# A change to a kernel

A Trainium2 kernel in raw Bass. Each change is traced through the code before it is run; then its result is given, and at the end why.

## The inputs

From the reference program:

~~~python
kernel_name = 'mk_gps_d1_gnn_r8_39b3cf'
~~~

The reference program's inputs, by name, type and shape:

~~~text
x: float32 [1250, 512]
src: int32 [20000]
dst: int32 [20000]
L0_gnn_W1: float32 [512, 512]
L0_gnn_b1: float32 [512]
L0_gnn_gamma: float32 [512]
L0_gnn_beta: float32 [512]
L0_gnn_W2: float32 [512, 512]
L0_gnn_b2: float32 [512]
L0_mix_Wq: float32 [512, 512]
L0_mix_bq: float32 [512]
L0_mix_Wk: float32 [512, 512]
L0_mix_bk: float32 [512]
L0_mix_Wv: float32 [512, 512]
L0_mix_bv: float32 [512]
L0_mix_Wo: float32 [512, 512]
L0_mix_bo: float32 [512]
L0_ffn_router_w: float32 [64, 512]
L0_ffn_w1: float32 [256, 512]
L0_ffn_b1: float32 [256]
L0_ffn_w2: float32 [512, 256]
L0_ffn_b2: float32 [512]
~~~

## The kernel

This version passes the check below. Parts that the changes do not touch are left out, as marked.

~~~python
from contextlib import ExitStack
import concourse.bass as bass
from concourse import mybir
F32 = mybir.dt.float32
F32R = mybir.dt.float32r
BF16 = mybir.dt.bfloat16
FP16 = mybir.dt.float16
I32 = mybir.dt.int32
U32 = mybir.dt.uint32
U16 = mybir.dt.uint16
ALU = mybir.AluOpType
ACT = mybir.ActivationFunctionType
AX_X = mybir.AxisListType.X
P = 128
# ... lines 15 to 17 left out
        self.eng, self.sem, self.n = eng, sem, 0
# ... lines 19 to 22 left out
def gps_layer(nc, x, src, dst, W1, b1, gamma, beta, W2, b2, WqT, bq, WkT, bk, WvT, bv, WoT, bo,
              rwT, w1T, fb1, w2T, fb2, out):
    T, D = x.shape
    NB = -(-T // P)
    TP = NB * P
    LAST = T - (NB - 1) * P
    KC = D // P
    H = 8
    DH = D // H
    NPAIR = H // 2
# ... lines 33 to 35 left out
    E = src.shape[0]
    EP = max(p for p in range(1, P + 1) if E % p == 0)
    EC = E // EP
    KR = max(r for r in range(1, P + 1) if EC % r == 0)
    KK = EC // KR
    KCOLS = 8
    HALF = KCOLS // 2
    ZW = 1280
    NKC = EC // KCOLS
    NCOPY = 3
    FILLS = 2
    CSIZE = TP * TP
# ... lines 48 to 56 left out
    key_dram = nc.dram_tensor("key_scratch", [EC, EP], F32, kind="Internal").ap()
    c_dram = [nc.dram_tensor(f"count_scratch{r}", [CSIZE + P, 1], U16, kind="Internal").ap() for r in range(NCOPY)]
    with ExitStack() as ctx:
        def sb(name, shape, dt):
            return ctx.enter_context(nc.sbuf_tensor(name, shape, dt))
        def sem(name):
            return ctx.enter_context(nc.semaphore(name))
# ... lines 64 to 66 left out
        before = sb("before", [P, P], F32)
        iota_f = sb("iota_f", [P, P], F32)
        later = sb("later", [P, P], F32)
        key_pc = sb("key_pc", [P, EC], F32)
        key_off = sb("key_off", [P, EC], F32)
        key_sum = sb("key_sum", [P, EC], F32)
        key_idx = sb("key_idx", [P, EC], I32)
        dump = sb("dump", [P, 1], F32)
        zeros = sb("zeros", [P, ZW], U16)
        key_val = sb("key_val", [P, EC], U16)
# ... lines 77 to 79 left out
        nt_a = sb("nt_a", [P, NB], F32)
        rowsum = sb("rowsum", [P, NG], F32)
        negr = sb("negr", [P, NG], F32)
        negmax = sb("negmax", [P, 2], F32)
        dinv = sb("dinv", [P, NB], F32)
        deg = sb("deg", [P, NB], F32)
        var_c = sb("var_c", [P, NB], F32)
        vecs = sb("vecs", [P, 5 * KC + FC], F32)
        bq_sb, bk_sb, gamma_sb, beta_sb, bv_sb = (vecs[:, r * KC:(r + 1) * KC] for r in range(5))
        fb1_sb = vecs[:, 5 * KC:5 * KC + FC]
        nbias = sb("nbias", [P, NB], F32)
        small = sb("small", [P, 2 * KC], F32)
        top8 = sb("top8", [P, NB, 8], F32)
        idx8 = sb("idx8", [P, NB, 8], U32)
        arena_base = -(-nc.sbuf_base // 64) * 64
        def at(name, kib, shape, dt):
            return nc.alloc_sbuf_tensor_at(name, shape, dt, offset=arena_base + int(kib * KIB))
        H1 = at("H1", 177, [P, NB, D], F32)
        VV = at("VV", 0, [P, H, NB, P], F32R)
        XT = [at("xt_hi", 40, [P, KC, TP], F32R), at("xt_lo", 60, [P, KC, TP], F32R)]
        WH = [[at(f"w{r}_{'hl'[k]}", 80 + 16 * r + 8 * k, [P, KC, D], F32R) for k in range(2)] for r in range(2)]
        WRAW = [at(f"wraw{r}", 112 + 8 * r, [P, KC, D], F32) for r in range(2)]
        X = at("X", 128, [P, NB, D], F32)
        QF = [at(f"qf{r}", 128 + 15 * r, [P, TP], F32) for r in range(2)]
        QH = [at(f"qh{r}", 133 + 15 * r, [P, TP], F32R) for r in range(2)]
# ... lines 105 to 112 stand in the diff
        key_rows = at("key_rows", 150, [KR, KK, EP], F32)
        vec_rows = at("vec_rows", 151, [5 * KC + FC, P], F32)
        QS = [at(f"qs{r}", 0 + 20 * r, [P, 2, TP], F32R) for r in range(2)]
        KS = [at(f"ks{r}", 10 + 20 * r, [P, TP], F32R) for r in range(2)]
        VS = [at(f"vs{r}", 15 + 20 * r, [P, NB, P], F32R) for r in range(2)]
        PT = [[at(f"pt{r}{'hl'[k]}", 40 + 20 * r + 10 * k, [P, NB, 2 * P], F32R) for k in range(2)] for r in range(2)]
        SN = [at(f"sn{r}", 80 + 5 * r, [P, T], F32) for r in range(2)]
        PR = [at(f"pr{r}", 90 + 5 * r, [P, TP], F32) for r in range(2)]
        OP = at("OP", 100, [P, NPAIR, TP], F32)
        OM = at("OM", 120, [P, NPAIR, TP], F32)
        ON = [at("on_hi", 40, [P, NPAIR, TP], F32R), at("on_lo", 60, [P, NPAIR, TP], F32R)]
        WO = [at("wo_hi", 0, [P, KC, D], F32R), at("wo_lo", 8, [P, KC, D], F32R)]
        WO_RAW = at("wo_raw", 140, [P, KC, D], F32)
        head_rows = at("head_rows", 155, [P, D], F32R)
        sums_t = [at("sums_hi", 80, [H, TP], F32R), at("sums_lo", 150, [H, TP], F32R)]
        bo_all = at("bo_all", 75, [P, D], F32)
        XR = at("XR", 120, [P, NB, D], F32)
        ACC = at("ACC", 157, [P, NB, D], F32)
        CT_AT = [16, 21, 26, 31, 85, 90, 95, 140, 145, 150]
        CL_AT = [[120, 122.5, 125], [127.5, 130, 132.5], [85, 87.5, 90], [92.5, 95, 97.5], [135, 137.5, 36]]
        CL = [[at(f"cl{n}_{r}", CL_AT[n][r], [P, TP], U16) for r in range(NCOPY)] for n in range(5)]
        CTR = [at(f"ctr{b}", CT_AT[b], [P, TP], F32R) for b in range(NB)]
        HS = [at("hs_hi", 100, [P, NB, D], F32R), at("hs_lo", 177, [P, NB, D], F32R)]
        W2H = [at("w2_hi", 0, [P, KC, D], F32R), at("w2_lo", 8, [P, KC, D], F32R)]
        dinv_all = at("dinv_all", 36, [P, TP], F32)
# ... lines 138 to 142 left out
        GR = [at("gr_hi", 120, [P, KC, TP], F32R), at("gr_lo", 55, [P, KC, TP], F32R)]
# ... lines 144 to 153 left out
        XN = [at(f"xn{r}", kib, [P, D], F32) for r, kib in enumerate((51, 53, 75, 77))]
        X2T = [at("x2t_hi", 55, [P, KC, TP], F32R), at("x2t_lo", 120, [P, KC, TP], F32R)]
        ones_r = at("ones_r", 79, [33, P], F32R)
        gate = at("gate", 79.5, [P, NB], F32)
        zsum = at("zsum", 79.625, [P, NB], F32)
        l1neg = at("l1neg", 79.75, [P, NB], F32)
        fb2_row = at("fb2_row", 80, [1, D], F32)
        LG = at("LG", 82, [P, NB, NE], F32)
        HF = at("HF", 100, [P, FC, TP], F32)
        HFH = [at("hf_hi", 110, [P, FC, TP], F32R), at("hf_lo", 140, [P, FC, TP], F32R)]
        EL = at("EL", 150, [P, NB, NE], F32)
        MR = at("MR", 152.5, [P, NB, NE], F32)
        PS = ctx.enter_context(nc.psum_tensor("PS", [P, 8, 512], F32))
        ps_flat = PS[:, :, :].rearrange("p a b -> p (a b)")
        const_done = sem("const_done")
        x_pad = sem("x_pad")
        x_in = [sem(f"x_in{b}") for b in range(NB)]
        bias_in = sem("bias_in")
        vec_in = sem("vec_in")
        vec_done = sem("vec_done")
        ln_ready = sem("ln_ready")
        edge_in = sem("edge_in")
        w_in = [sem(f"w_in{n}") for n in range(4)]
        w_hi = sem("w_hi")
        w_lo = sem("w_lo")
# ... lines 179 to 185 stand in the diff
        key_ps = sem("key_ps")
        key_in = sem("key_in")
        krow_in = [sem(f"krow_in{r}") for r in range(2)]
        krow_half_in = [sem(f"krow_half_in{r}") for r in range(2)]
        key_part = sem("key_part")
        key_cmp = sem("key_cmp")
        idx_ready = sem("idx_ready")
        scat_done = [sem(f"scat_done{r}") for r in range(NCOPY)]
        xn_ready = sem("xn_ready")
        xt_ps = sem("xt_ps")
        xt_hi = sem("xt_hi")
        xt_lo = sem("xt_lo")
        v_ps = sem("v_ps")
        v_hi = sem("v_hi")
        v_lo = sem("v_lo")
        v_out = sem("v_out")
        h1_ps = sem("h1_ps")
        h1_done = sem("h1_done")
        qk_ps = sem("qk_ps")
        qk_act = sem("qk_act")
        qk_lo = sem("qk_lo")
        ks_ps = sem("ks_ps")
        ks_read = sem("ks_read")
        qk_out = [sem("qk_out0"), sem("qk_out1")]
# ... lines 210 to 252 left out
        gr_lo = sem("gr_lo")
# ... lines 254 to 257 left out
        h2_b = sem("h2_b")
# ... lines 259 to 264 left out
        x2t_hi = sem("x2t_hi")
        x2t_lo = sem("x2t_lo")
        f_in = sem("f_in")
        f_hi = sem("f_hi")
        f_lo = sem("f_lo")
        lg_ps = sem("lg_ps")
        el_done = sem("el_done")
        mk_done = sem("mk_done")
        ps_pos = sem("ps_pos")
        u_ps = sem("u_ps")
        u_gelu = sem("u_gelu")
        u_hi = sem("u_hi")
        u_lo = sem("u_lo")
        y_ps = sem("y_ps")
        y_done = sem("y_done")
        out_done = sem("out_done")
        block = ctx.enter_context(nc.Block())
        def blk(b):
            return slice(b * P, (b + 1) * P)
        PARTS = [(0, 4), (4, NB)]
        QK_BANK = [n % 4 for n in range(18)] + [4, 5, 7, 3, 4, 5]
        KEY_V = 8
        KEY_QK = [0, 1, 2, 2, 3, 4, 4, 5, 5]
        KEY_LOAD = {1: 2, 2: 3, 4: 4, 5: 5, 6: 6, 7: 7, 8: 8, 9: 9}
# ... lines 289 to 295 stand in the diff
            return ps_flat[:, 3 * 512 + b0 * P:3 * 512 + b1 * P].rearrange("p (b t) -> p b t", b=b1 - b0)
        def row_bcast(v):
            return v.rearrange("(a n) -> a n", a=1).to_broadcast([P, v.shape[0]])
        def w_view(w):
            return w.rearrange("(c p) n -> p c n", p=P)
        @block.sync
        def _(sp):
            def load_x(b):
                n = P if b < NB - 1 else LAST
                if b == NB - 1:
                    sp.wait_ge(x_pad, 1)
                sp.dma_start(X[0:n, b, :], x[b * P:b * P + n, :]).then_inc(x_in[b], 16)
            load_x(0)
            load_x(1)
            sp.dma_start(WRAW[0][:, :, :], w_view(WvT)).then_inc(w_in[0], 16)
            load_x(2)
            load_x(3)
            sp.dma_start(WRAW[1][:, :, :], w_view(W1)).then_inc(w_in[1], 16)
            for b in range(4, NB):
                load_x(b)
            sp.wait_ge(key_made, 1)
            sp.dma_start(key_dram.rearrange("(k r) p -> r k p", r=KR), key_rows[:, :, :]).then_inc(key_out, 16)
            key_flat = key_dram.rearrange("c p -> (c p)")
            def load_keys(n):
                if n >= 2:
                    sp.wait_ge(key_cmp, n - 1)
                rows = key_flat[n * KCOLS * EP:(n + 1) * KCOLS * EP]
                sp.dma_start(krow[n % 2][:, :], row_bcast(rows)).then_inc(krow_in[n % 2], 16)
            sp.wait_ge(key_out, 16)
            load_keys(0)
            load_keys(1)
            def load_weight(r, w):
                sp.wait_ge(w_lo, r + 1)
                sp.dma_start(WRAW[r][:, :, :], w_view(w)).then_inc(w_in[2 + r], 16)
            def load_stack(h, slot, half):
                rows = bass.ds(h * DH, DH)
                part = slice(half * DH, (half + 1) * DH)
                sp.dma_start(QS[slot][part, :, :].bitcast(F32),
                             q_dram[:, rows, :].rearrange("l d t -> d l t")).then_inc(stack_in[slot], 16)
                sp.dma_start(KS[slot][part, :].bitcast(F32), k_dram[half, rows, :]).then_inc(stack_in[slot], 16)
            def load_values(h, slot):
                sp.dma_start(VS[slot][:, :, :].bitcast(F32).rearrange("p b d -> p (b d)"),
                             v_dram[:, bass.ds(h, 1), :].rearrange("p a n -> p (a n)")).then_inc(vs_in[slot], 16)
            for b in range(NB):
                sp.wait_ge(v_lo, b + 1)
                sp.dma_start(v_dram[:, :, blk(b)], VV[:, :, b, :].bitcast(F32)).then_inc(v_out, 16)
                if b in KEY_LOAD:
                    load_keys(KEY_LOAD[b])
                if b == 3:
# ... lines 345 to 351 stand in the diff
                    load_stack(0, 0, 0)
                    load_stack(0, 0, 1)
                    load_values(0, 0)
                sp.wait_ge(qk_lo, NT * (j + 1))
                pr, d = j % NPAIR, (k_dram if j < NPAIR else q_dram)
                sp.dma_start(d[0, blk(pr), :], QH[j % 2][:, :].bitcast(F32)).then_inc(qk_out[j % 2], 16)
                sp.dma_start(d[1, blk(pr), :], QL[j % 2][:, :].bitcast(F32)).then_inc(qk_out[j % 2], 16)
                for n in range(KEY_V + KEY_QK[j] + 2, min(KEY_V + KEY_QK[j + 1] + 2, KEY_FULL)):
# ... lines 360 to 376 stand in the diff
            sp.dma_start(WO_RAW[:, :, :], w_view(WoT)).then_inc(wo_in, 16)
            for p in range(1, NPAIR):
                load_half(4 * p - 2)
                for s in range(2):
                    for half in range(2):
                        sp.wait_ge(s_ready, (p - 1) * (2 * NB) + (s + 1) * NB + 2 * half)
                        load_stack(p * 2 + s, s, half)
                        if (s, half) == (0, 1):
                            load_half(4 * p - 1)
                        if (s, half) == (1, 0) and 4 * p + 1 < 2 * (NKC - KEY_FULL):
                            load_half(4 * p + 1)
                    sp.wait_ge(av_done, (p - 1) * NB + (s + 1) * (NB // 2))
                    load_values(p * 2 + s, s)
                    if s == 0 and 4 * p < 2 * (NKC - KEY_FULL):
                        load_half(4 * p)
            sp.wait_ge(av_done, NG // 2)
            sp.wait_ge(o_sum, NPAIR - 1)
            for r in range(NCOPY):
                sp.wait_ge(scat_done[r], 16 * COPY_OF.count(r))
            for b in range(NB):
                n = CL_SET[b]
                if b == 4:
                    sp.wait_ge(o_sum, NPAIR + NT - 1)
                if n in CL_SET[:b]:
                    former = max(k for k in range(b) if CL_SET[k] == n)
                    sp.wait_ge(ct_ready, former + 1)
                for r in range(NCOPY):
                    sp.dma_start(CL[n][r][:, :],
                                 c_dram[r][b * P * TP:(b + 1) * P * TP, :].rearrange("(p s) a -> p (s a)", p=P)
# ... lines 406 to 408 left out
            sp.dma_start(b2_all[:, :], row_bcast(b2)).then_inc(w2_in, 16)
            sp.dma_start(bo_all[:, :], row_bcast(bo)).then_inc(xr_in, 16)
# ... lines 411 to 419 left out
            for b in range(NB):
                n = P if b < NB - 1 else LAST
                sp.wait_ge(y_done, b + 1)
                sp.dma_start(out[b * P:b * P + n, :], ACC[0:n, b, :]).then_inc(out_done, 16)
            sp.wait_ge(out_done, 16 * NB)
        def one(ap3):
            return ap3.rearrange("p a d -> p (a d)")
        @block.gpsimd
        def _(gp):
            link = Chain(gp, pool)
            nc.gpsimd.memset(X[:, NB - 1, :], 0.0).then_inc(x_pad, 1)
            nc.gpsimd.memset(zeros[:, :], 0.0).then_inc(zeros_set, 1)
            nc.gpsimd.memset(ones_m[:, :], 1.0)
            link(nc.gpsimd.iota(dump[:, :], pattern=[[0, 1]], base=CSIZE, channel_multiplier=1,
                                allow_small_or_imprecise_dtypes=True))
            link(nc.gpsimd.memset(head_ones[:, :], 0.0))
            link(nc.gpsimd.memset(head_ones[0:DH, 0:DH], 1.0))
            link(nc.gpsimd.memset(head_ones[DH:P, DH:P], 1.0))
            nc.gpsimd.memset(ident[:, :], 0.0)
            link(nc.gpsimd.memset(before[:, :], 1.0))
            nc.gpsimd.affine_select(out=ident[:, :], in_=ident[:, :], compare_op=ALU.not_equal, fill=1.0,
                                    base=0, pattern=[[-1, P]], channel_multiplier=1)
            nc.gpsimd.affine_select(out=before[:, :], in_=before[:, :], compare_op=ALU.is_gt, fill=0.0,
                                    base=0, pattern=[[1, P]], channel_multiplier=-1)
# ... lines 444 to 484 stand in the diff
            gp.wait_ge(qk_out[1], 32 * NPAIR)
            link(nc.gpsimd.memset(head_rows[:, :].bitcast(F32), 1.0))
            link(nc.gpsimd.affine_select(out=head_rows[:, :], in_=head_rows[:, :].bitcast(F32), compare_op=ALU.is_ge, fill=0.0,
                                         base=0, pattern=[[1, D]], channel_multiplier=-DH))
            nc.gpsimd.affine_select(out=head_rows[:, :], in_=head_rows[:, :].bitcast(F32), compare_op=ALU.is_ge, fill=0.0,
                                    base=DH - 1, pattern=[[-1, D]], channel_multiplier=DH).then_inc(head_rows_done, 1)
            for c in range(64, EC):
                scatter(c)
            gp.wait_ge(const_done, 1)
            for b in range(NB):
                gp.wait_ge(ct_ready, b + 1)
                nc.gpsimd.tensor_tensor(CTR[b][:, blk(b)], CTR[b][:, blk(b)].bitcast(F32), ident[:, :],
                                        ALU.add).then_inc(ct_self, 1)
            gp.wait_ge(xr_in, 16 * (NB + 1))
            for b in range(NB):
                n = P if b < NB - 1 else LAST
                gp.wait_ge(wo_out, b + 1)
                nc.gpsimd.tensor_tensor(ACC[0:n, b, :], ACC[0:n, b, :], XR[0:n, b, :], ALU.add).then_inc(xr_add, 1)
            for b in range(NB):
                gp.wait_ge(xr_add, b + 1)
                nc.gpsimd.tensor_tensor(ACC[:, b, :], ACC[:, b, :], bo_all[:, :], ALU.add).then_inc(acc_done, 1)
        @block.scalar
        def _(act):
            def xt_high(b):
                act.wait_ge(xt_ps, b + 1)
                nc.scalar.activation(XT[0][:, :, bass.ds(b * P, P)],
                                     PS[:, bass.ds(b % 2, 1), :].rearrange("p a (c t) -> p (a c) t", c=KC),
                                     ACT.Copy).then_inc(xt_hi, 1)
            def v_high(b):
                act.wait_ge(v_ps, b + 1)
                nc.scalar.activation(VV[:, :, b, 0:DH], PS[:, b % 2 + 2, :].rearrange("p (h d) -> p h d", h=H),
                                     ACT.Copy).then_inc(v_hi, 1)
            def x_norm(b):
                act.wait_ge(ln_ready, 1 if b < 4 else 2 if b < 7 else 3)
                nc.scalar.activation(X[:, b, :], X[:, b, :], ACT.Identity, scale=rstd[:, b:b + 1],
                                     bias=nbias[:, b:b + 1]).then_inc(xn_ready, 1)
            def weight_high(n):
                for half in range(2):
                    c = slice(half * KC // 2, (half + 1) * KC // 2)
                    nc.scalar.activation(WH[n % 2][0][:, c, :], WRAW[n % 2][:, c, :], ACT.Copy).then_inc(w_hi, 1)
            act.dma_start(e_dst[:, :, :], dst.rearrange("(k r p) -> r k p", k=KK, p=EP)).then_inc(edge_in, 16)
            act.dma_start(e_src[:, :, :], src.rearrange("(k r p) -> r k p", k=KK, p=EP)).then_inc(edge_in, 16)
            for r, vec in enumerate((bq, bk, gamma, beta, bv, fb1)):
# ... lines 528 to 547 stand in the diff
                weight_high(n + 2)
            act.wait_ge(vec_done, 1)
            act.wait_ge(xn_ready, NB)
            act.wait_ge(xt_ps, NB)
            def exp_step(p, i):
                g = p * (2 * NB) + i
                act.wait_ge(s_neg, g + 1)
                if not (first(p) and i < 2):
                    act.wait_ge(pt_ps, g * 2 - 2)
                nc.scalar.activation(PR[i % 2][:, 0:T], SN[i % 2][:, :], ACT.Exp, scale=-1.0,
                                     bias=negmax[:, i % 2:i % 2 + 1],
                                     accum_out=rowsum[:, bass.ds(g, 1)]).then_inc(p_exp, 1)
            def hi_step(p, i):
                g = p * (2 * NB) + i
                if i % 2 == 0 and not (first(p) and i < 4):
                    act.wait_ge(av_done, p * NB + i // 2 - 1)
                for part, (b0, b1) in enumerate(PARTS):
                    act.wait_ge(pt_ps, g * 2 + (part + 1))
                    nc.scalar.activation(PT[i // 2 % 2][0][:, b0:b1, (i % 2) * P:(i % 2 + 1) * P], pt_banks(b0, b1),
                                         ACT.Copy).then_inc(pt_hi, 1)
            def out_step(p, k):
                a, m = ((OP, OM) if k < NB // 2 else (OM, OP))
                cols = slice((k % (NB // 2)) * 2 * P, (k % (NB // 2) + 1) * 2 * P)
                act.wait_ge(av_done, p * NB + k + 1)
                keep, move = ((slice(0, DH), slice(DH, P)) if k < NB // 2 else (slice(DH, P), slice(0, DH)))
# ... lines 573 to 577 left out
            for j in range(2 * NPAIR):
# ... lines 579 to 586 left out
                for t, (c0, w) in enumerate(TILES):
# ... lines 588 to 590 left out
                    nc.scalar.activation(QH[j % 2][:, c0:c0 + w], PS[:, QK_BANK[n], 0:w], ACT.Relu,
                                         bias=bias).then_inc(qk_act, 1)
# ... lines 593 to 687 left out
            with act.Fori(0, NB) as b:
                act.wait_ge(h2_b, b + 1)
# ... lines 690 to 723 left out
        def _(ve):
# ... lines 725 to 763 left out
            def compare_keys(n):
                ve.wait_ge(krow_in[n % 2], 16 * (n // 2 + 1))
                for i in range(KCOLS):
                    c = n * KCOLS + i
                    last = V.scalar_tensor_tensor(key_eq[0:EP, i, :], krow[n % 2][0:EP, i * EP:(i + 1) * EP],
                                                  key_pc[0:EP, c:c + 1], later[0:EP, 0:EP], ALU.is_equal, ALU.mult,
                                                  accum_out=key_sum[0:EP, c:c + 1])
                last.then_inc(key_cmp, 1)
                ve.wait_ge(key_cmp, n + 1)
                index_keys(n)
            def index_keys(n):
                if n + 1 in IDX_CHUNKS:
                    c = slice(IDX_CHUNKS[IDX_CHUNKS.index(n + 1) - 1] * KCOLS, (n + 1) * KCOLS)
                    link(V.scalar_tensor_tensor(key_off[0:EP, c], key_sum[0:EP, c], 200.0, key_off[0:EP, c],
                                                ALU.is_lt, ALU.mult))
                    V.tensor_copy(key_val[0:EP, c], key_sum[0:EP, c])
                    V.tensor_scalar(key_idx[0:EP, c], key_off[0:EP, c], dump[0:EP, :], None,
# ... lines 781 to 808 left out
            link(V.tensor_copy(key_pc[0:EP, :], PS[0:EP, 7, 0:EC]))
            V.tensor_copy(vecs[:, :], PS[:, 7, EC:EC + 5 * KC + FC]).then_inc(vec_done, 1)
            link(V.tensor_scalar(key_off[0:EP, :], key_pc[0:EP, :], dump[0:EP, :], None, ALU.subtract))
# ... lines 812 to 823 left out
                    ln_factors(7, NB)
                elif b == 2:
                    compare_keys(1)
                elif b == NB - 2:
                    weight_low(2)
                    compare_keys(b - 2)
                elif b > 3:
                    compare_keys(b - 2)
            weight_low(3)
            def first(p):
                return type(p) is int and p == 0
            def neg_step(p, i):
                g = p * (2 * NB) + i
                ve.wait_ge(s_ready, g + 1)
                if not (first(p) and i < 2):
                    ve.wait_ge(p_exp, g - 1)
                V.tensor_scalar(SN[i % 2][:, :], ps_flat[:, 0:T], negr[:, bass.ds(g, 1)], None, ALU.mult, ALU.min,
                                accum_out=negmax[:, i % 2:i % 2 + 1]).then_inc(s_neg, 1)
            def divisors():
                ve.wait_ge(ks_ps, 1)
                link(V.tensor_scalar(negr[:, :], PS[:, 6, 0:NG], EPS_K, None, ALU.add))
                link(V.reciprocal(negr[:, :], negr[:, :]))
                link(V.tensor_scalar(negr[:, :], negr[:, :], -1.0, None, ALU.mult))
            for j in range(2 * NPAIR):
# ... lines 848 to 856 stand in the diff
                for n in range(KEY_V + KEY_QK[j], KEY_V + KEY_QK[j + 1]):
                    compare_keys(n)
            for s in range(2):
                V.memset(PR[s][:, T:TP], 0.0).then_inc(p_pad, 1)
            def lo_step(p, i):
                g = p * (2 * NB) + i
                q = slice((i % 2) * P, (i % 2 + 1) * P)
                for part, (b0, b1) in enumerate(PARTS):
                    ve.wait_ge(pt_hi, g * 2 + (part + 1))
                    V.tensor_tensor(PT[i // 2 % 2][1][:, b0:b1, q], pt_banks(b0, b1),
                                    PT[i // 2 % 2][0][:, b0:b1, q].bitcast(F32), ALU.subtract).then_inc(pt_lo, 1)
            def pair_sum(p):
                ve.wait_ge(o_out, NB * p + NB)
                V.tensor_tensor(one(OP[:, bass.ds(p, 1), :]), one(OP[:, bass.ds(p, 1), :]), one(OM[:, bass.ds(p, 1), :]),
                                ALU.add).then_inc(o_sum, 1)
            def compare_late(k):
                n, i = k // HALF, k % HALF
                c = KEY_FULL * KCOLS + k
                if i == 0:
                    ve.wait_ge(krow_half_in[n % 2], 16 * (n // 2 + 1))
                    if n > 0:
                        ve.wait_ge(key_part, n)
                cmp = V.scalar_tensor_tensor(key_half[0:EP, i, :], krow_half[n % 2][0:EP, i * EP:(i + 1) * EP],
                                             key_pc[0:EP, c:c + 1], later[0:EP, 0:EP], ALU.is_equal, ALU.mult,
                                             accum_out=key_sum[0:EP, c:c + 1])
                if i == HALF - 1:
                    cmp.then_inc(key_part, 1)
            def att_steps(p):
                for i in range(0 if p > 0 else 2, 2 * NB):
                    neg_step(p, i)
                    k = 4 * HALF * p + i - 4
                    if 4 <= i and k < EC - KEY_FULL * KCOLS:
                        compare_late(k)
                        if k % KCOLS == KCOLS - 1:
                            ve.wait_ge(key_part, 2 * (k // KCOLS + 1))
                            index_keys(KEY_FULL + k // KCOLS)
# ... lines 893 to 961 left out
            def add_copies(b):
                c = CL[CL_SET[b]]
                ve.wait_ge(ct_in[CL_SET[b]], 16 * NCOPY * CL_SET[:b + 1].count(CL_SET[b]))
# ... lines 965 to 1009 left out
            def relu_low(c):
                ve.wait_ge(gr_relu, c + 1)
                V.tensor_tensor(GR[1][:, c, :], G[:, c, :], GR[0][:, c, :].bitcast(F32), ALU.subtract).then_inc(gr_lo, 1)
# ... lines 1013 to 1023 left out
            def h2_bias(b):
                ve.wait_ge(h2_ps, b + 1)
                V.tensor_tensor(one(ht[:, bass.ds(b % 2, 1), :]), one(PS[:, bass.ds((b + 4) % 8, 1), :]), b2_all[:, :],
                                ALU.add).then_inc(h2_b, 1)
# ... lines 1028 to 1053 left out
            def x2t_low(b):
                ve.wait_ge(x2t_hi, b + 1)
                V.tensor_tensor(X2T[1][:, :, blk(b)], PS[:, 2 + b % 2, :].rearrange("p (c t) -> p c t", c=KC),
                                X2T[0][:, :, blk(b)].bitcast(F32), ALU.subtract).then_inc(x2t_lo, 1)
            def layernorm_2(b0, b1):
                layernorm(b0, b1, lambda b: ACC[:, b, :], lambda b: XN[b % 4][:, :],
                          lambda b: ve.wait_ge(x2t_ps, b - 3) if b >= 4 else None,
                          lambda b: ve.wait_ge(x2_done, b + 1), xn2_ready)
            def hidden_low(t):
                c0, w = TILES[t]
                for f in range(FC):
                    ve.wait_ge(u_hi, FC * t + f + 1)
                    V.tensor_tensor(HFH[1][:, f, c0:c0 + w], HF[:, f, c0:c0 + w], HFH[0][:, f, c0:c0 + w].bitcast(F32),
                                    ALU.subtract).then_inc(u_lo, 1)
            ve.wait_ge(f_lo, 5)
            ve.wait_ge(acc_done, NB)
            for b in range(4):
                x2_add(b)
            layernorm_2(0, 4)
            x2_add(4)
            x2_add(5)
            x2t_low(0)
            x2t_low(1)
            x2_add(6)
            x2t_low(2)
            x2t_low(3)
            x2_add(7)
# ... lines 1081 to 1088 stand in the diff
            def route(b0, b1, bank):
                n = b1 - b0
                ve.wait_ge(lg_ps, b1)
                lg = ps_flat[:, bank * 512:bank * 512 + n * 2 * NE].rearrange("p (b e) -> p b e", e=2 * NE)
                link(V.tensor_copy(LG[:, b0:b1, :], lg[:, :, 0:NE]))
                link(V.tensor_tensor(LG[:, b0:b1, :], LG[:, b0:b1, :], lg[:, :, NE:2 * NE], ALU.add))
                for b in range(b0, b1):
                    last = V.max(top8[:, b, :], LG[:, b, :])
                link(last)
                for b in range(b0, b1):
                    last = V.max_index(idx8[:, b, :], top8[:, b, :], LG[:, b, :])
                link(last)
                V.tensor_scalar(l1neg[:, b0:b1], top8[:, b0:b1, 0], -1.0, None, ALU.mult)
                link(V.tensor_copy(idxf[:, b0:b1, :], idx8[:, b0:b1, :]))
                V.tensor_tensor(MK[:, b0:b1, :], cols.to_broadcast([P, n, NE]),
                                idxf[:, b0:b1, 0:1].to_broadcast([P, n, NE]), ALU.is_equal)
                link(V.tensor_tensor(EL[:, b0:b1, :], cols.to_broadcast([P, n, NE]),
                                     idxf[:, b0:b1, 1:2].to_broadcast([P, n, NE]), ALU.is_equal))
                link(V.tensor_tensor(MK[:, b0:b1, :], MK[:, b0:b1, :], EL[:, b0:b1, :], ALU.add))
                for b in range(max(b0, 1), b1):
                    last = V.tensor_tensor(MR[:, b, :], MR[:, b - 1, :], MK[:, b - 1, :], ALU.add)
                    if b < b1 - 1:
                        link(last)
                last.then_inc(mk_done, 1)
                ve.wait_ge(mk_done, 1 if b0 == 0 else 2)
# ... lines 1114 to 1133 left out
        def _(pe):
# ... lines 1135 to 1149 left out
            for k in range(KK):
                nc.tensor.transpose(PS[0:EP, 7, k * KR:(k + 1) * KR], key_rows[:, k, :], ident[0:KR, 0:KR])
            pe.wait_ge(vec_in, 16 * 6)
            nv = 5 * KC + FC
            nc.tensor.transpose(PS[:, 7, EC:EC + nv], vec_rows[:, :], ident[0:nv, 0:nv]).then_inc(key_ps, 1)
# ... lines 1155 to 1173 left out
            def scores(p, i):
# ... lines 1175 to 1177 left out
                if first(p) and i == 0:
                    pe.wait_ge(qk_act, 18)
# ... lines 1180 to 1186 left out
            def key_sums(j):
                pe.wait_ge(qk_act, NT * (j + 1))
# ... lines 1189 to 1196 left out
            for j in range(2 * NPAIR):
# ... lines 1198 to 1200 left out
                for t, (c0, w) in enumerate(TILES):
# ... lines 1202 to 1204 left out
                    if n >= 4:
                        pe.wait_ge(qk_act, n - 3)
# ... lines 1207 to 1211 left out
            def transposes(p, i):
                g = p * (2 * NB) + i
                if first(p) and i < 2:
                    pe.wait_ge(p_pad, i + 1)
                    pe.wait_ge(qk_act, 2 * NPAIR * NT)
# ... lines 1217 to 1328 left out
                    agg1(n, b)
                if b == 4:
                    turn_roots(0)
                if b == 7:
                    pe.wait_ge(rt_done, NT + 1)
                    turn_roots(1)
                    spread_roots(0)
                if b == 8:
                    pe.wait_ge(rt_done, NT + 2)
                    spread_roots(1)
                if b == 9:
                    pe.wait_ge(dr_done, 1)
                    spread_roots(2)
            pe.wait_ge(dr_done, NT)
            for n in range(2 * NT, KC * NT):
                if n >= 8:
                    pe.wait_ge(g_done, n - 7)
                for b in range(NB):
                    agg1(n, b)
            def h2_part(b, c):
                for k, (i, j) in enumerate(((0, 0), (0, 1), (1, 0))):
                    last = MM(PS[:, (b + 4) % 8, :], GR[i][:, c, blk(b)], W2H[j][:, c, :],
                              start=c == 0 and k == 0, stop=c == KC - 1 and k == 2)
                if c == KC - 1:
# ... lines 1353 to 1366 stand in the diff
            def agg2(b):
                if b < 4:
                    pe.wait_ge(h2_b, (3, 4, 5, 6)[b])
                else:
                    pe.wait_ge(x2_done, b - 3)
                for d in range(NB):
                    if b == 0:
                        pe.wait_ge(h2_lo, d + 1)
                    for l in range(2):
                        last = MM(PS[:, A2_BANKS[b % 4], :], CTR[d][:, blk(b)], H2[l][:, d, :],
                                  start=d == 0 and l == 0, stop=d == NB - 1 and l == 1)
                last.then_inc(a2_ps, 1)
            def transpose_x2(b):
                pe.wait_ge(xn2_ready, b + 1)
                if b >= 2:
                    pe.wait_ge(x2t_lo, b - 1)
                for c in range(KC):
                    last = nc.tensor.transpose(PS[:, 2 + b % 2, c * P:(c + 1) * P], XN[b % 4][:, c * P:(c + 1) * P],
                                               ident[:, :])
                last.then_inc(x2t_ps, 1)
            def logits(b):
                pe.wait_ge(x2t_lo, b + 1)
                if b == 0:
                    pe.wait_ge(f_lo, 3)
                bank, c0 = (4, 5, 2)[b // 4], b % 4 * 2 * NE
                for c in range(KC):
                    MM(PS[:, bank, c0:c0 + 2 * NE], X2T[0][:, c, blk(b)], RW[:, c, :], start=c == 0, stop=False)
                for c in range(KC):
                    last = MM(PS[:, bank, c0:c0 + NE], X2T[1][:, c, blk(b)], RW[:, c, 0:NE], start=False, stop=c == KC - 1)
                last.then_inc(lg_ps, 1)
# ... lines 1397 to 1414 left out
                pe.wait_ge(f_lo, 5)
                bank = PS[:, Y_BANKS[b % 6], :]
                MM(bank, ones_r[:, :], FB2[:, :], start=True, stop=False)
                steps = [(HFH[i][:, f, blk(b)], F2[j][:, f, :]) for f in range(FC) for i, j in ((0, 0), (0, 1), (1, 0))]
                for k, (l, r) in enumerate(steps):
                    last = MM(bank, l, r, start=False, stop=k == len(steps) - 1)
                last.then_inc(y_ps, 1)
            for b in range(6):
                agg2(b)
            transpose_x2(0)
            transpose_x2(1)
            agg2(6)
            transpose_x2(2)
            transpose_x2(3)
            logits(0)
            logits(1)
            agg2(7)
            logits(2)
            logits(3)
            agg2(8)
            agg2(9)
            transpose_x2(4)
            transpose_x2(5)
            hidden(0, 0)
# ... lines 1439 to 1448 stand in the diff
            hidden(1, 1)
            hidden(2, 0)
            hidden(2, 1)
            for b in range(3):
                ffn_out(b)
            pe.wait_ge(mk_done, 2)
            mk_f, mr_f = (t[:, :, :].rearrange("p b e -> p (b e)") for t in (MK, MR))
            for bank, c in ((4, slice(0, 512)), (5, slice(512, NB * NE))):
                w = c.stop - c.start
                MM(PS[:, bank, 0:w], before[:, :], mk_f[:, c], start=True, stop=False)
                last = MM(PS[:, bank, 0:w], ones_m[:, :], mr_f[:, c], start=False, stop=True)
            last.then_inc(ps_pos, 1)
            for b in range(3, NB):
                ffn_out(b)
_TRANSPOSED = {'L0_mix_Wq', 'L0_mix_Wk', 'L0_mix_Wv', 'L0_mix_Wo', 'L0_ffn_router_w', 'L0_ffn_w1', 'L0_ffn_w2'}
_INS = ['x', 'src', 'dst', 'L0_gnn_W1', 'L0_gnn_b1', 'L0_gnn_gamma', 'L0_gnn_beta', 'L0_gnn_W2', 'L0_gnn_b2',
        'L0_mix_Wq', 'L0_mix_bq', 'L0_mix_Wk', 'L0_mix_bk', 'L0_mix_Wv', 'L0_mix_bv', 'L0_mix_Wo', 'L0_mix_bo',
        'L0_ffn_router_w', 'L0_ffn_w1', 'L0_ffn_b1', 'L0_ffn_w2', 'L0_ffn_b2']
def kernel(**inputs):
    import numpy as _np
    import concourse.bacc as _bacc
    from concourse import mybir as _mybir
    from concourse.bass_utils import run_bass_kernel_spmd as _run
    nc = _bacc.Bacc("TRN2", target_bir_lowering=False, num_devices=1)
# ... lines 1473 to 1483 left out
~~~

## The check

Each version is built for the chip and then run in the instruction-level simulator with its race detector on. The run must end, and the outputs must be finite and agree with the reference within bounds. A version can fail by a data race, a semaphore race, a deadlock, NaN or inf, wrong values, a read of memory that it has not written, or a refusal by the build. The simulator fills memory that was never written with NaN and refuses most reads of bytes that still belong to an earlier tile.

## Change 1, to the kernel above

~~~diff
--- before.py
+++ after.py
@@ -105,8 +105,8 @@
         QL = [at(f"ql{r}", 138 + 15 * r, [P, TP], F32R) for r in range(2)]
         b1_all = at("b1_all", 160, [P, D], F32)
         key_eq = at("key_eq", 166, [P, KCOLS, EP], BF16)
-        key_half = at("key_half", 154, [P, HALF, EP], BF16)
-        krow_half = [at(f"krow_half{r}", 150 + 2 * r, [P, HALF * EP], F32) for r in range(2)]
+        key_half = at("key_half", 166, [P, HALF, EP], BF16)
+        krow_half = [at(f"krow_half{r}", 172 + 2 * r, [P, HALF * EP], F32) for r in range(2)]
         krow = [at(f"krow{r}", 168 + 4 * r, [P, KCOLS * EP], F32) for r in range(2)]
         e_dst = at("e_dst", 148, [KR, KK, EP], I32)
         e_src = at("e_src", 149, [KR, KK, EP], I32)
@@ -179,7 +179,7 @@
         dve = sem("dve_step")
         pool = sem("pool_step")
         zeros_set = sem("zeros_set")
-        fill_out = [sem(f"fill_out{r}") for r in range(2)]
+        fill_out = [sem(f"fill_out{m}") for m in range(NCOPY * FILLS)]
         dump_out = sem("dump_out")
         key_made = sem("key_made")
         key_out = sem("key_out")
@@ -289,7 +289,7 @@
         KEY_FULL = KEY_V + KEY_QK[-1]
         CL_SET = [0, 1, 2, 3, 4, 0, 1, 4, 0, 1]
         IDX_CHUNKS = [0, 1, 2, 4, 6, 8, 10, 12] + list(range(13, NKC + 1))
-        COPY_OF = [0, 1] * 6 + [(2, 0, 1)[c % 3] for c in range(EC - 12)]
+        COPY_OF = [0, 1] * 4 + [(2, 0, 1)[c % 3] for c in range(EC - 8)]
         C_PARTS = [(0, 4), (4, 7), (7, NB)]
         ROOTS = [(0, 7), (7, NB)]
         def pt_banks(b0, b1):
@@ -345,7 +345,17 @@
                     load_weight(0, WkT)
                 if b == 5:
                     load_weight(1, WqT)
+            def load_half(n):
+                if n >= 2:
+                    sp.wait_ge(key_part, n - 1)
+                first_key = KEY_FULL * KCOLS * EP + n * HALF * EP
+                sp.dma_start(krow_half[n % 2][:, :],
+                             row_bcast(key_flat[first_key:first_key + HALF * EP])).then_inc(krow_half_in[n % 2], 16)
             for j in range(2 * NPAIR):
+                if j == 2 * NPAIR - 1:
+                    sp.wait_ge(key_cmp, KEY_FULL - 1)
+                    load_half(0)
+                    load_half(1)
                 if j == NPAIR + 1:
                     sp.wait_ge(v_out, 16 * NB)
                     sp.wait_ge(qk_out[0], 32 * (NPAIR // 2 + 1))
@@ -360,17 +370,9 @@
                     load_keys(n)
             sp.wait_ge(qk_out[0], 32 * NPAIR)
             sp.wait_ge(qk_out[1], 32 * NPAIR)
-            def load_half(n):
-                if n >= 2:
-                    sp.wait_ge(key_part, n - 1)
-                first_key = KEY_FULL * KCOLS * EP + n * HALF * EP
-                sp.dma_start(krow_half[n % 2][:, :],
-                             row_bcast(key_flat[first_key:first_key + HALF * EP])).then_inc(krow_half_in[n % 2], 16)
             load_stack(1, 1, 0)
             sp.wait_ge(s_ready, 1)
             load_stack(1, 1, 1)
-            load_half(0)
-            load_half(1)
             sp.wait_ge(s_ready, 3)
             load_values(1, 1)
             sp.wait_ge(s_ready, 9)
@@ -444,41 +446,23 @@
             nc.gpsimd.iota(iota_f[:, :], pattern=[[1, P]], base=0, channel_multiplier=0,
                            allow_small_or_imprecise_dtypes=True).then_inc(const_done, 1)
             gp.wait_ge(zeros_set, 1)
-            gp.wait_ge(w_in[0], 16)
-            gp.wait_ge(w_in[1], 16)
             for r in range(NCOPY):
                 gp.dma_start(c_dram[r][CSIZE:CSIZE + P, :].rearrange("(a p) n -> a (p n)", a=1),
                              zeros[0:1, 0:P]).then_inc(dump_out, 16)
-            def fill(m):
-                r, k = m // FILLS, m % FILLS
-                rows = c_dram[r][0:CSIZE, :].rearrange("(p c k) a -> p c (k a)", p=P, k=ZW)
-                n = CSIZE // (P * ZW * FILLS)
-                if m >= 2:
-                    gp.wait_ge(fill_out[m % 2], 16 * (m // 2))
-                gp.dma_start(rows[:, k * n:(k + 1) * n, :],
-                             zeros[:, None, :].to_broadcast([P, n, ZW])).then_inc(fill_out[m % 2], 16)
             def scatter(c):
                 r = COPY_OF[c]
                 if c % KCOLS == 0 and c // KCOLS in IDX_CHUNKS:
                     gp.wait_ge(idx_ready, IDX_CHUNKS.index(c // KCOLS) + 1)
                 if r not in COPY_OF[:c]:
                     gp.wait_ge(dump_out, 16 * NCOPY)
-                    for m in range(2):
-                        gp.wait_ge(fill_out[m], 16 * (r + 1) * FILLS // 2)
+                    for m in range(r * FILLS, (r + 1) * FILLS):
+                        gp.wait_ge(fill_out[m], 16)
                 else:
                     gp.wait_ge(scat_done[r], 16 * COPY_OF[:c].count(r))
                 nc.gpsimd.indirect_dma_start(
                     out=c_dram[r], out_offset=bass.IndirectOffsetOnAxis(ap=key_idx[0:EP, c:c + 1], axis=0),
                     in_=key_val[0:EP, c:c + 1], in_offset=None, compute_op=ALU.add).then_inc(scat_done[r], 16)
-            for m in range(4):
-                fill(m)
-            for c in range(4):
-                scatter(c)
-            fill(4)
-            for c in range(4, 8):
-                scatter(c)
-            fill(5)
-            for c in range(8, 64):
+            for c in range(64):
                 scatter(c)
             gp.wait_ge(h1_done, NB)
             gp.wait_ge(ks_ps, 1)
@@ -528,20 +512,32 @@
                 n = vec.shape[0] // P
                 act.dma_start(vec_rows[r * KC:r * KC + n, :], vec.rearrange("(c p) -> c p", p=P)).then_inc(vec_in, 16)
             act.dma_start(b1_all[:, :], row_bcast(b1)).then_inc(bias_in, 16)
+            def fill(m):
+                r, k = m // FILLS, m % FILLS
+                rows = c_dram[r][0:CSIZE, :].rearrange("(p c k) a -> p c (k a)", p=P, k=ZW)
+                n = CSIZE // (P * ZW * FILLS)
+                act.dma_start(rows[:, k * n:(k + 1) * n, :],
+                              zeros[:, None, :].to_broadcast([P, n, ZW])).then_inc(fill_out[m], 16)
             act.wait_ge(w_in[0], 16)
             weight_high(0)
             xt_high(0)
             xt_high(1)
             act.wait_ge(w_in[1], 16)
             weight_high(1)
+            act.wait_ge(zeros_set, 1)
+            fill(0)
+            fill(1)
             x_norm(2)
             x_norm(3)
+            fill(2)
             for b in range(NB):
                 v_high(b)
                 if b + 2 < NB:
                     xt_high(b + 2)
                 for n in ((4, 5), (6,), (7, 8), (9,))[b] if b < 4 else ():
                     x_norm(n)
+                if b in (0, 2, 4):
+                    fill(3 + b // 2)
             for n in range(2):
                 act.wait_ge(w_in[n + 2], 16)
                 act.wait_ge((v_ps, h1_ps)[n], NB)
@@ -848,9 +844,9 @@
                 f, hi, lo = QF[j % 2], QH[j % 2], QL[j % 2]
                 for t, (c0, w) in enumerate(TILES):
                     n, c = NT * j + t, slice(c0, c0 + w)
-                    ve.wait_ge(qk_act, n + 1)
                     if j == 2 * NPAIR - 1 and t < 2:
                         neg_step(0, t)
+                    ve.wait_ge(qk_act, n + 1)
                     V.tensor_tensor(lo[:, c], f[:, c], hi[:, c].bitcast(F32), ALU.subtract).then_inc(qk_lo, 1)
                 if j == NPAIR:
                     divisors()
@@ -1081,8 +1077,10 @@
             layernorm_2(4, 8)
             x2_add(8)
             x2_add(9)
+            x2t_low(4)
+            x2t_low(5)
             layernorm_2(8, NB)
-            for b in range(4, NB):
+            for b in range(6, NB):
                 x2t_low(b)
             hidden_low(0)
             cols = iota_f[:, None, 0:NE]
@@ -1353,14 +1351,20 @@
                     last.then_inc(h2_ps, 1)
             pe.wait_ge(w2_lo, 1)
             pe.wait_ge(g_done, KC * NT - 3)
-            for c in range(KC):
+            for c in range(2):
                 pe.wait_ge(gr_lo, c + 1)
                 for b in range(5):
                     h2_part(b, c)
             pe.wait_ge(g_done, KC * NT)
-            for b in range(5, NB):
-                if b >= 8:
-                    pe.wait_ge(h2_b, b - 7)
+            for c in range(2):
+                for b in range(5, 8):
+                    h2_part(b, c)
+            for c in range(2, KC):
+                pe.wait_ge(gr_lo, c + 1)
+                for b in range(8):
+                    h2_part(b, c)
+            for b in range(8, NB):
+                pe.wait_ge(h2_b, b - 7)
                 for c in range(KC):
                     h2_part(b, c)
             A2_BANKS = (6, 7, 0, 1)
@@ -1439,10 +1443,12 @@
             transpose_x2(6)
             transpose_x2(7)
             hidden(0, 1)
-            for b in range(4, 8):
-                logits(b)
-                if b < 6:
-                    transpose_x2(b + 4)
+            logits(4)
+            logits(5)
+            transpose_x2(8)
+            transpose_x2(9)
+            logits(6)
+            logits(7)
             hidden(1, 0)
             logits(8)
             logits(9)
~~~

### Trace

1. Hunks, in order.
 - key_half moves to 166 KiB (on key_eq); krow_half to 172 and 174 KiB (on krow[1]).
 - fill_out becomes six semaphores.
 - COPY_OF alternates copies 0 and 1 for 8 columns instead of 12, then cycles 2, 0, 1.
 - load_half is defined earlier on SP; halves 0 and 1 load at j = 7 behind `sp.wait_ge(key_cmp, KEY_FULL - 1)`.
 - Pool loses its fills and two w_in waits; scatter waits on new fill semaphores.
 - ACT issues the six fills.
 - DVE runs neg_step(0, t) before the qk_act wait.
 - x2t_low(4) and (5) precede layernorm_2(8, NB).
 - h2_part gets a new loop order over banks 0 to 7.
 - Logits and transposes are reordered on PE.

2. Sizes. CT_AT has ten entries and H = 8, so NB = 10, TP = 1280; an 8 KiB weight gives D = 512, KC = 4. KEY_FULL = 8 + 5 = 13. The unconditional load_half(11) at p = 3 needs at least 12 halves; krow at a 4 KiB spacing caps EP at 128. Late keys k stay below 64, so EC is at most 168.

3. New addresses. key_half takes at most 4*128*2 = 1 KiB, 166 to 167. Each krow_half takes at most 2 KiB, so the pair ends by 176, inside krow[1]'s 172 to 176 and below H1 at 177. Printed tenants over 172 to 176 are krow[1] and ACC (157 to 177).

4. Can load_half(0) overwrite krow[1] before it has been compared? krow[1] holds odd chunks; the last is 11. The last load of a full chunk is 12, at SP j = 3 (`range(12, 13)`), into krow[0]. Chunk 11 raises key_cmp to 12 through `last.then_inc(key_cmp, 1)`, exactly the value waited for. That increment sits on the last of the chunk's eight compares, so all eight reads are finished. Chunk 12 remains in krow[0], 168 to 172, untouched.

5. Can that wait hang? DVE compares 8 at j = 0, 9 at j = 1, 10 at j = 3, 11 at j = 4, 12 at j = 6. SP reaches j = 7 having passed qk_lo for j = 6, later than chunk 11. Loading 11 happens at SP j = 1 behind key_cmp 10, met by chunk 9 at DVE j = 1. There is no circle.

6. key_half against key_eq: both are DVE outputs. Compare 12 is followed by a wait for key_cmp 13 before any compare_late, so the overlay is ordered. For n > 0 compare_late waits for key_part n; load_half(2) waits for key_part 1. ACC over the same bytes is written in the output projection; its writer is left out. The last late compare falls within att_steps(3), ahead of that group's last scores.

7. Fills. n = 1280*1280/(128*1280*2) = 5, so each fill is [128, 5, 1280] U16 from a repeated source to DRAM. Plain copies without cast are what ACT's DMA path takes, and the Trainium skill's DMA page allows a source to repeat. ACT runs `act.wait_ge(zeros_set, 1)` before fill(0), so zeros is written. m runs 0, 1, 2, then 3, 4, 5 at b = 0, 2, 4: each once.

8. Does every scatter follow its fill? Copy 0 (c = 0) waits on m = 0, 1; copy 1 (c = 1) on 2, 3; copy 2 first appears at c = 8 and waits on 4, 5. Each semaphore has one DMA and is waited at the full 16, which the DMA page says is when all data has landed. dump_out is waited at 48, the sum of all three, before each copy's first scatter. Later scatters on a copy wait for its complete earlier count, including c = 11 on copy 2 after c = 8. COPY_OF has 8 + EC - 8 = EC entries, and SP's final waits use its counts, so the totals match.

9. Removed w_in waits: Pool reads neither WRAW, and the printed reader waits on w_in itself. Pool's waiting for fill 5 needs ACT v_high(4), hence PE and DVE progress; Pool's ident, before and x_pad precede scatter(0), and its next contributions follow h1_done. The visible chain has no dependence of v_ps 5 on a scatter.

10. neg_step at j = 7: n = 21 and 22. It still waits for s_ready 1 and 2. It reads banks 0 to 2; ACT's n = 21, 22 are in banks 3 and 4, so there is no shared bank. Does the lost qk_act 22 protect SN? SN[0] and SN[1] cover 80 to 90, over WH[0] (Wk), last used by PE at n = 11. DVE has already waited for qk_act 21 at n = 20, which covers that. negr was written by divisors at j = 4, linked. No DVE result formerly produced before neg_step is now produced after it, so the s_ready wait gains no new obstacle.

11. h2_part. First loop: c = 0, 1 with b = 0..4, banks 4, 5, 6, 7, 0, after g_done 9. Pending n = 9, 10, 11 are indicated by `pe.wait_ge(g_done, n - 7)` to reuse banks 1, 2, 3. Only after g_done 12 do b = 5..7 write banks 1, 2, 3. Then c = 2, 3 wait for gr_lo 3, 4 and finish b = 0..7. Eight groups are open, each alone in a bank, with one start at c = 0, so no start clears another group's bits.

12. h2_ps rises at c = 3 in b order 0 to 7, so h2_bias reads the right finished bank. b = 8 reuses bank 4 after h2_b 1; b = 9 reuses bank 5 after h2_b 2. The first h2_ps needs gr_lo 4 as it did before. agg2 waits 3, 4, 5, 6 free banks 6, 7, 0, 1 respectively.

13. The tail. x2t_low(4) needs transpose_x2(4), which needs xn2_ready 5 (layernorm_2(4, 8), earlier on DVE) and x2t_lo 3. PE's preceding agg2(8) and (9) need x2_done 5, 6. layernorm_2(8, NB) itself requires x2t_ps 5 and 6, so transposes 4 and 5 were already upstream. ACT's x2t_hi order is left out; whether it waits for layernorm_2(8, NB) first cannot be read.

14. PE next: transposes 6, 7 need lo 5, 6, now given earlier. Logits 4, 5 need lo 5, 6. Transposes 8, 9 need xn2_ready 9, 10 and lo 7, 8; lo 7, 8 follow transposes 6, 7. Logits 6, 7 follow lo 7, 8. Banks 2 and 3 are refilled only behind lo b-1; logits 4 to 7 use bank 5. lg_ps still rises in b order.

15. Weighing: no printed fault. The riskiest new access is the half load over krow[1], closed by `sp.wait_ge(key_cmp, KEY_FULL - 1)`; the remaining doubt is the unseen ACT order at the tail. The forecast is a pass.

Verdict before the run: it passes the check (chance of passing: 84 in 100).

### Result

The version passed the check.

## Why change 1 passed

A near version failed with a data race:

~~~text
RaceCondition: Single-core race (core 0)
WRITE(key_half_68) without proper synchronization with prior op READ(ql1_65) that updates qk_out1 to 128, but this WRITE only waited on qk_out1 >= 96. The prior op is SDMA packets on HWDGE queue of SP (qSPDynamicHW) engines 0,1,2,3,4,5,6,7,8,9,10,11,12,13,14,15 (#60 on engine 0).
Prior Instruction I-271 :  SP DMACopy out=[dt.float32@q_scratch_set+1146880:[[1280, 128], [1, 1280]]] in=[dt.float32@ql1_65_set:[[1280, 128], [1, 1280]]] queue=qSPDynamicHW mode=Copy oob_is_err=True cce_op=AluOpType.bypass single_packet=False ant_dge_precooked=True  update:S[qk_out1]+=16
[cut]
~~~

From that version to this one:

~~~diff
--- before.py
+++ after.py
@@ -106,5 +106,5 @@
         b1_all = at("b1_all", 160, [P, D], F32)
         key_eq = at("key_eq", 166, [P, KCOLS, EP], BF16)
-        key_half = at("key_half", 154, [P, HALF, EP], BF16)
+        key_half = at("key_half", 166, [P, HALF, EP], BF16)
         krow_half = [at(f"krow_half{r}", 172 + 2 * r, [P, HALF * EP], F32) for r in range(2)]
         krow = [at(f"krow{r}", 168 + 4 * r, [P, KCOLS * EP], F32) for r in range(2)]
~~~

The fragile place is the scratch `key_half`, which DVE writes in `compare_late`. Before the change it sat at 154 KiB, inside `QL[1]` (138 + 15 = 153, to 158 KiB). It was safe there because SP issued `load_half(0)` only after `sp.wait_ge(qk_out[1], 32 * NPAIR)`, that is 128. `compare_late` waits on `krow_half_in`, so it inherited that order.

The change issues `load_half(0)` at j = 7, before that wait, so the inherited order is gone. The near version had the early load and the new `krow_half` addresses but left `key_half` at 154. Its message names exactly that pair: WRITE(key_half) against READ(ql1), the store of `QL[1]` to `q_dram`, with `qk_out1` waited only to 96 of 128.

The line that keeps this version right is `key_half = at("key_half", 166, [P, HALF, EP], BF16)`. It now lies on `key_eq`, which only DVE compares write in the printed code, and `ve.wait_ge(key_cmp, n + 1)` puts compare 12 before the first late compare. The moved `krow_half` pair lies on `krow[1]`, whose last full chunk, 11, is finished at `key_cmp` 12, the value of `sp.wait_ge(key_cmp, KEY_FULL - 1)`. The rule, a compute write laid over a buffer that a DMA of SP stores from needs an ordering wait, direct or inherited, against that store, comes from the code and the message.

On a chip. No chip run of this version is shown, and a pass in the simulator leaves that open.

The trace in hindsight. The forecast was right. Steps 3, 4 and 6 decided it: the new addresses, key_cmp 12 for `krow[1]`, and key_cmp 13 for `key_half`. The trace did not see why the old address had been safe: it never noted that the early load lost the `qk_out` waits, nor that 154 lay in `QL[1]`.

Step 6's "falls within att_steps(3)" was left unproven in the trace, but it holds: src has 20000 entries, so EP is 125 and EC is 160, and the last late compare, k = 55, is in att_steps(3). The pass settles, in the simulator, the ACC doubt of step 6 and the unseen ACT order of step 13. Steps 9 and 11 also leaned on left-out lines.

To carry over. When a load is moved ahead of a wait, list every buffer that its consumers write as well as the load's own target: scratch overlaid on a buffer still being stored by DMA may have relied on that wait through the load's semaphore.
